# A change to a kernel

A Trainium2 kernel in Tile. Each change is traced through the code before it is run; then its result is given, and at the end why.

## The inputs

From the reference program:

~~~python
kernel_name = 'mk_adj_seq_d1_adj_256_870abe'
def setup_inputs(seed: int = 0):
    np.random.seed(seed)
    _w = jnp.asarray
    def _rec_inputs():
        import jax
        import jax.numpy as jnp
        _gk = jax.random.key(seed)
        x = -9.806e-05 + 1 * jax.random.normal(jax.random.fold_in(_gk, 1), (16, 1024, 256), jnp.float32)
        _a = jax.random.bernoulli(jax.random.fold_in(_gk, 2), 0.00390625, (1024, 1024))
        _a = jnp.logical_or(_a, jnp.swapaxes(_a, -1, -2))
        _a = jnp.logical_or(_a, jnp.eye(1024, dtype=bool))
        _af = _a.astype(jnp.float32)
        _af = _af * jax.random.uniform(jax.random.fold_in(_gk, 3), (1024, 1024), jnp.float32, 0.05, 0.189921)
        adj = _af
        return x, adj
    x, adj = _rec_inputs()
    def _L0_gnn_setup():
        import jax, jax.numpy as jnp
        import numpy as np
        B, C, D = (16, 128, 256)
        key = jax.random.key(seed)
        ks = jax.random.split(key, 12)
        s = 0.05
        return {'h_t': jax.random.normal(ks[0], (B, C, D), jnp.float32), 'A_a': jax.random.normal(ks[1], (C, C), jnp.float32) * s, 'A_m': jax.random.normal(ks[2], (C, C), jnp.float32) * s, 'W1': jax.random.normal(ks[3], (2 * D, D), jnp.float32) * s, 'b1': jax.random.normal(ks[4], (D,), jnp.float32) * s, 'W2': jax.random.normal(ks[5], (D, 1), jnp.float32) * s, 'b2': jax.random.normal(ks[6], (1,), jnp.float32) * s, 'Wa': jax.random.normal(ks[7], (D, D), jnp.float32) * s, 'ba': jax.random.normal(ks[8], (D,), jnp.float32) * s, 'Wm': jax.random.normal(ks[9], (D, D), jnp.float32) * s, 'bm': jax.random.normal(ks[10], (D,), jnp.float32) * s, 'beta1': jnp.float32(1.0), 'beta2': jnp.float32(1.0), 'beta3': jnp.float32(1.0)}
    _L0_gnn_all = _L0_gnn_setup()
    _L0_gnn_in = {k: v for k, v in _L0_gnn_all.items() if k in ('W1', 'b1', 'W2', 'b2', 'Wa', 'ba', 'Wm', 'bm', 'beta1', 'beta2', 'beta3', )}
    del _L0_gnn_all
    return {
        "x": x,
        "adj": adj,
        "L0_gnn_W1": _L0_gnn_in["W1"],
        "L0_gnn_b1": _L0_gnn_in["b1"],
        "L0_gnn_W2": _L0_gnn_in["W2"],
        "L0_gnn_b2": _L0_gnn_in["b2"],
        "L0_gnn_Wa": _L0_gnn_in["Wa"],
        "L0_gnn_ba": _L0_gnn_in["ba"],
        "L0_gnn_Wm": _L0_gnn_in["Wm"],
        "L0_gnn_bm": _L0_gnn_in["bm"],
        "L0_gnn_beta1": _L0_gnn_in["beta1"],
        "L0_gnn_beta2": _L0_gnn_in["beta2"],
        "L0_gnn_beta3": _L0_gnn_in["beta3"],
    }
~~~

## The kernel

This version passes the check below. Parts that the changes do not touch are left out, as marked.

~~~python
from contextlib import ExitStack
import concourse.bass as bass
import concourse.tile as tile
from concourse import bass_isa, mybir
from concourse._compat import with_exitstack
FP = mybir.dt.float32
FR = mybir.dt.float32r
I32 = mybir.dt.int32
AF = mybir.ActivationFunctionType
ALU = mybir.AluOpType
AX = mybir.AxisListType
P = 128
@with_exitstack
def kernel_body(
    ctx: ExitStack,
    tc: tile.TileContext,
    x: bass.AP,
    xT: bass.AP,
    adj: bass.AP,
    adjT: bass.AP,
    W1: bass.AP,
    b1: bass.AP,
# ... lines 23 to 32 left out
):
    nc = tc.nc
    B, N, D = x.shape
    NT = N // P
    DC = D // P
    GB = 4
    NG = B // GB
    GD = GB * D
    W = 64
    NW = P // W
    TW = 5
    E = TW * P
    S = 24
    U = W // 2
    V = 16
    FROM = [0, 11, 24, 37, 48]
    NEW = [0] + [v + V for v in FROM[:-1]]
    RC = 5 + S
    BIG = float(N * N)
    assert D == 256 and DC == 2 and NW == 2 and S % 8 == 0 and FROM[-1] + V == W and len(FROM) == TW
    const = ctx.enter_context(tc.tile_pool(name="const", bufs=1))
    dram = ctx.enter_context(tc.tile_pool(name="dram", bufs=1, space=bass.MemoryType.DRAM))
    table = [dram.tile([N, 2 * GD], FP, name=f"table{g}") for g in range(NG)]
    adj_flat = adjT.rearrange("v (u one) -> (v u) one", one=1)
    x_rows = x.rearrange("b n d -> n b d")
    xT_rows = xT.rearrange("b (c p) n -> p (b c) n", p=P)
    def load_rows(src, n, name, engine=nc.scalar, at_=None):
        t = const.tile([P, n], FP, name=name) if at_ is None else at_
        engine.dma_start(t, bass.AP(tensor=src.tensor, offset=src.offset, ap=[[0, P], [1, n]]))
        return t
    def load_weights(src, name, engine=nc.scalar):
        t = const.tile([P, DC, D], FP, name=name)
        engine.dma_start(t, src.rearrange("(c p) k -> p c k", p=P))
        return t
    w_u = load_weights(W1[0:D], "w_u")
    def fixed(shape, name, dt=FP):
        return const.tile(shape, dt, name=name)
    ones = fixed([P, 2], "ones")
    nc.vector.memset(ones[:, 0:1], 1.0)
    nc.vector.memset(ones[:, 1:2], -1.0)
    nc.scalar.activation(fixed([P, 2], "gated"), ones, AF.Sigmoid)
    ukey = fixed([P, N], "ukey")
    nc.vector.tensor_tensor_scan(ukey, ones[:, 0:1].to_broadcast([P, N]), ones[:, 1:2].to_broadcast([P, N]),
                                 float(N + 1), ALU.mult, ALU.add)
    upto = fixed([P, E], "upto")
    nc.vector.tensor_scalar(upto, ukey[:, :E], -1.0, float(N), ALU.mult, ALU.add)
    rows32 = fixed([P, 32], "rows32")
    nc.vector.transpose(rows32, upto[:, :32])
    row = rows32[:, 0:1]
    for q in range(1, P // 32):
        sl = slice(32 * q, 32 * q + 32)
        nc.vector.tensor_scalar(row[sl], row[sl], float(32 * q), None, ALU.add)
    late = fixed([P, 1], "late")
    nc.vector.tensor_scalar(late, row, float(W), None, ALU.is_ge)
    soon = fixed([P, 1], "soon")
    nc.vector.tensor_scalar(soon, row, float(W), None, ALU.is_lt)
    inw = fixed([P, 1], "inw")
    nc.vector.scalar_tensor_tensor(inw, late, -float(W), row, ALU.mult, ALU.add)
    bounds = fixed([P, 2, TW], "bounds")
    for j in range(TW):
        nc.gpsimd.memset(bounds[:, 0, j:j + 1], float(NEW[j]))
        nc.gpsimd.memset(bounds[:, 1, j:j + 1], float(FROM[j]))
    reached = fixed([P, TW], "reached")
    nc.vector.tensor_scalar(reached, bounds[:, 0, :], inw, None, ALU.is_le)
    start_ = fixed([P, TW], "start_")
    nc.vector.tensor_scalar(start_, upto[:, :TW], float(P), BIG, ALU.mult, ALU.add)
    nc.vector.tensor_tensor(start_, start_, reached, ALU.mult)
    nc.vector.tensor_scalar(start_, start_, -BIG, None, ALU.add)
    until = fixed([P, 1], "until")
    nc.vector.tensor_scalar(bounds[:, 1, :], bounds[:, 1, :], inw, None, ALU.is_le, ALU.add, accum_out=until)
    nc.vector.tensor_scalar(until, until, float(P), None, ALU.mult)
    place = fixed([P, TW, V], "place")
    for j in range(TW):
        nc.gpsimd.tensor_copy(place[:, j, :], upto[:, FROM[j]:FROM[j] + V])
    ident = fixed([P, P], "ident")
    nc.vector.tensor_scalar(ident, upto[:, :P], row, None, ALU.is_equal)
    slot, nth = fixed([P, E], "slot"), upto[:, :S]
    for j in range(TW):
        for half in range(2):
            nc.gpsimd.tensor_copy(
                slot[:, j * P + half * W:j * P + half * W + W].rearrange("p (e f g) -> p e f g", e=2, f=8),
                upto[:, j * P:(j + 1) * P].rearrange("p (e g half f) -> p half e f g", e=2, g=4, half=2)[:, half ^ j % 2])
    spot = fixed([P, 2], "spot")
    before = fixed([P, P], "before")
    for j in range(2):
        nc.vector.scalar_tensor_tensor(before, slot[:, j * P:(j + 1) * P], float(-j * P), ident, ALU.add, ALU.mult,
                                       accum_out=spot[:, j:j + 1])
    nc.vector.tensor_scalar(before, upto[:, :P], row, None, ALU.is_gt)
    nc.vector.tensor_scalar(before[:, W:], before[:, W:], late, None, ALU.mult)
    slot_of = fixed([P, NW, TW], "slot_of")
    for j in range(2):
        nc.vector.tensor_scalar(slot_of[:, 0, j::2], upto[:, j:TW:2], float(P), spot[:, j:j + 1], ALU.mult, ALU.add)
    nc.vector.tensor_copy(slot_of[:, 1, :], slot_of[:, 0, :])
    unit = fixed([P, P], "unit", FR)
    nc.vector.tensor_scalar(unit, upto[:, :P], 0.0, None, ALU.is_ge)
    edge = fixed([P, 1], "edge")
    nc.vector.tensor_scalar(edge, inw, 0.0, None, ALU.is_equal)
    def spread(parts, v):
        nc.vector.tensor_copy(parts, v)
        nc.vector.tensor_tensor(parts[W:], v[W:], parts[W:].bitcast(FP), ALU.subtract)
        nc.vector.tensor_scalar(parts, parts.bitcast(FP), edge, None, ALU.mult)
    b1_p = fixed([P, D], "b1_p", FR)
    bias_p = fixed([P, D], "bias_p", FR)
    uidx = const.tile([P, NT * NW, TW], I32, name="uidx")
    vidx = const.tile([P, NT * NW, TW], I32, name="vidx")
    val = const.tile([P, NT * NW, TW], FP, name="val")
    onehot = const.tile([P, NT * NW, TW, V], mybir.dt.bfloat16, name="onehot")
    whose = const.tile([P, NT * NW, E], mybir.dt.uint8, name="whose")
    thr = const.tile([P, NT], FP, name="thr")
    rest = const.tile([P, NT], FP, name="rest")
    nc.gpsimd.memset(val, 0.0)
    turns = const.tile([P, NT + 1], I32, name="turns")
    main = ctx.enter_context(ExitStack())
    gat = main.enter_context(tc.tile_pool(name="gat", bufs=1))
    one = main.enter_context(tc.tile_pool(name="one", bufs=1))
    big = main.enter_context(tc.tile_pool(name="big", bufs=2))
    hts = main.enter_context(tc.tile_pool(name="hts", bufs=1))
    wk = main.enter_context(tc.tile_pool(name="wk", bufs=3))
    lst = ExitStack()
    lists_done = lst.close
    lst = lst.enter_context(tc.tile_pool(name="lst", bufs=1))
    psc = main.enter_context(tc.tile_pool(name="psc", bufs=2, space=bass.MemoryType.PSUM))
    psa = main.enter_context(tc.tile_pool(name="psa", bufs=1, space=bass.MemoryType.PSUM))
    psm = main.enter_context(tc.tile_pool(name="psm", bufs=3, space=bass.MemoryType.PSUM))
    def small(name):
        return psm.tile([P, 512], FP, name="misc")
    def aside(vt):
        return psc.tile([P, GD], FP, name="pc") if vt < EARLY - 1 else small("pl")
    NF = 8
    at_slot, free = {}, list(range(NF))
    EARLY = 4
    fetched = []
    for i in range(NF):
        fetched.append(gat.tile([P, 2 * GD], FP, name=f"fetched{i}"))
    for unset in (fetched[NF - 3][:, :GD], fetched[NF - 2], fetched[NF - 1][:, GD:]):
        nc.gpsimd.memset(unset, 0.0)
    def lists(vt):
        key = fetched[vt + 1][:, :N] if vt < EARLY else lst.tile([P, N], FP, name="key", bufs=1)
        (nc.sync if vt < EARLY else nc.gpsimd).dma_start(key, adjT[vt * P:(vt + 1) * P, :])
        yield "load"
        R = lst.tile([P, RC], FP, name="R", bufs=4)
        top = R[:, 5:5 + S]
        count = lst.tile([P, 1], FP, name="count", bufs=4)
        unread = whose[:, vt * NW:(vt + 1) * NW, :].rearrange("p w e -> p (w e)")[:, :N]
        for c in range(0, N, N if vt < EARLY else N // 2):
            c = slice(c, c + (N if vt < EARLY else N // 2))
            nc.vector.scalar_tensor_tensor(key[:, c], key[:, c], 0.0, ukey[:, c], ALU.not_equal, ALU.mult)
            yield "op"
        yield "slot"
        nc.scalar.activation(unread, key, AF.Sign, accum_out=count)
        yield "cut"
        cand = lst.tile([P, N // P, 8], FP, name="cand", bufs=2)
        for c in range(N // P):
            nc.vector.max(cand[:, c, :], key[:, c * P:(c + 1) * P])
            if c < N // P - 1:
                yield "op"
        yield "cut"
        cut = lst.tile([P, 1], FP, name="cut", bufs=2)
        nc.vector.tensor_reduce(cut, cand[:, :, 7], AX.X, ALU.max)
        yield "op"
        keys = cand.rearrange("p c e -> p (c e)")
        nc.vector.scalar_tensor_tensor(keys, keys, cut, keys, ALU.is_ge, ALU.mult)
        yield "op"
        for s in range(0, S, 8):
            nc.vector.max(top[:, s:s + 8], keys)
            yield "op"
            if s + 8 < S:
                nc.vector.scalar_tensor_tensor(keys, keys, top[:, s + 7:s + 8], keys, ALU.is_lt, ALU.mult)
                yield "op"
        used = lst.tile([P, S], FP, name="used", bufs=4)
        nc.vector.tensor_scalar(used, top, 0.0, None, ALU.is_gt, ALU.add, accum_out=R[:, 0:1])
        yield "op"
        nc.vector.tensor_scalar(R[:, 2:3], row, float(N), float(vt * P * N), ALU.mult, ALU.add)
        yield "op"
        nc.vector.memset(R[:, 3:4], 1.0)
        yield "op"
        nc.vector.tensor_copy(R[:, 4:5], inw)
        yield "op"
        ahead_ = lst.tile([P, TW], FP, name="ahead", bufs=4)
        nc.vector.tensor_scalar(ahead_, reached, R[:, 0:1], None, ALU.mult)
        yield "step"
        pw = aside(vt)
        nc.tensor.matmul(pw[:, :TW], before, ahead_, start=True, stop=True)
        yield "wait"
        first = R[:, 1:2]
        from_ = lst.tile([P, TW], FP, name="from", bufs=4)
        nc.vector.tensor_tensor(from_, pw[:, :TW], start_, ALU.add)
        yield "op"
        nc.vector.tensor_reduce(first, from_, AX.X, ALU.max)
        yield "op"
        held = lst.tile([P, 1], FP, name="held", bufs=4)
        nc.vector.tensor_scalar(held, first, -1.0, until, ALU.mult, ALU.add)
        yield "op"
        nc.vector.tensor_scalar(held, held, 0.0, R[:, 0:1], ALU.max, ALU.min)
        yield "op"
        nc.vector.tensor_tensor(R[:, 0:1], held, first, ALU.add)
        yield "op"
        nc.vector.tensor_tensor(rest[:, vt:vt + 1], count, held, ALU.subtract)
        yield "cut"
        mark = lst.tile([P, E], FP, name="made", bufs=1)
        nc.vector.tensor_scalar(mark, slot, R[:, 0:1], None, ALU.is_lt)
        yield "op"
        none = lst.tile([P, 1], FP, name="none", bufs=4)
        nc.vector.tensor_scalar(none, held, 0.0, float(N + 1), ALU.is_equal, ALU.mult)
        yield "op"
        nc.vector.tensor_scalar(held, held, -1.0, None, ALU.add)
        yield "op"
        nc.vector.scalar_tensor_tensor(mark, slot, first, mark, ALU.is_ge, ALU.mult)
        yield "op"
        last = lst.tile([P, 1], FP, name="last", bufs=4)
        nc.vector.scalar_tensor_tensor(used, nth, held, top, ALU.is_equal, ALU.mult, accum_out=last)
        yield "op"
        nc.vector.tensor_tensor(thr[:, vt:vt + 1], last, none, ALU.add)
        yield "op"
        RR = lst.tile([P, NW, RC], FP, name="RR", bufs=2)
        few = lst.tile([P, E], mybir.dt.uint8, name="few", bufs=2)
        yield "slot"
        for w, mine in enumerate((soon, late)):
            nc.vector.tensor_scalar(RR[:, w, :], R, mine, None, ALU.mult)
        yield "step"
        nc.gpsimd.tensor_copy(few, mark)
        for w in range(NW):
            for h in range(2):
                nc.gpsimd.dma_start(whose[h * W:(h + 1) * W, vt * NW + w, :], few[w * W:(w + 1) * W])
        pe = aside(vt)
        for j in range(TW):
            nc.tensor.matmul(pe[:, j * NW * RC:(j + 1) * NW * RC], mark[:, j * P:(j + 1) * P],
                             RR.rearrange("p w r -> p (w r)"), start=True, stop=True)
        M = NW * TW
        L = lst.tile([P, M, RC], FP, name="L", bufs=2)
        nc.scalar.copy(L.rearrange("p (w j) r -> p w j r", w=NW),
                       pe[:, :M * RC].rearrange("p (j w r) -> p w j r", w=NW, r=RC))
        yield "wait"
        s_of = lst.tile([P, M], FP, name="s_of", bufs=2)
        nc.vector.tensor_tensor(s_of, slot_of.rearrange("p w j -> p (w j)"), L[:, :, 1], ALU.subtract)
        yield "op"
        eq = lst.tile([P, M, S], FP, name="eq", bufs=1)
        nc.vector.tensor_tensor(eq, nth.unsqueeze(1).to_broadcast([P, M, S]),
                                s_of.unsqueeze(2).to_broadcast([P, M, S]), ALU.is_equal)
        yield "op"
        nc.vector.tensor_tensor(eq, eq, L[:, :, 5:], ALU.mult)
        yield "op"
        k_of = lst.tile([P, M], FP, name="k_of", bufs=2)
        nc.vector.tensor_reduce(k_of, eq, AX.X, ALU.add)
        yield "op"
        sl = slice(vt * NW, (vt + 1) * NW)
        nc.vector.tensor_scalar(uidx[:, sl].rearrange("p w j -> p (w j)"), k_of, -1.0, float(N), ALU.mult, ALU.add)
        yield "op"
        nc.vector.tensor_tensor(k_of, L[:, :, 2], k_of, ALU.subtract)
        yield "op"
        nc.vector.scalar_tensor_tensor(k_of, L[:, :, 3], -BIG, k_of, ALU.mult, ALU.add)
        yield "op"
        nc.vector.tensor_scalar(vidx[:, sl].rearrange("p w j -> p (w j)"), k_of, BIG + N, None, ALU.add)
        yield "op"
        wanted.extend((i, j) for i in range(vt * NW, (vt + 1) * NW) for j in range(TW))
        yield "cut"
        col = L.rearrange("p (w j) r -> p w j r", w=NW)
        nc.vector.tensor_tensor(
            onehot[:, sl], place.unsqueeze(1).to_broadcast([P, NW, TW, V]),
            col[:, :, :, 4:5].to_broadcast([P, NW, TW, V]), ALU.is_equal)
    wanted = []
    def fetch_val(n):
        for i, j in wanted[:n]:
            nc.gpsimd.indirect_dma_start(
                out=val[:, i, j:j + 1], out_offset=None, in_=adj_flat,
                in_offset=bass.IndirectOffsetOnAxis(ap=vidx[:, i, j:j + 1], axis=0),
                bounds_check=N * N - 1, oob_is_err=False)
        del wanted[:n]
    longest = const.tile([P, NT], FP, name="longest")
    def count_rest():
        most = const.tile([P, 1], FP, name="most")
        nc.vector.tensor_reduce(most, longest, AX.X, ALU.max)
        nc.vector.tensor_copy(turns[:, :NT], longest)
        nc.vector.tensor_copy(turns[:, NT:], most)
    due = {}
    def after(step, f):
        due.setdefault(step, []).append(f)
    FIRST = 6
    order = [(g, vt) for some in (range(FIRST), range(FIRST, NT)) for g in range(2) for vt in some]
    again = [(g, vt) for g in range(2) for vt in range(FIRST, NT)]
    order += [(g, vt) for g in range(2, NG) for vt in range(NT)]
    hTs = {}
    NH = NT + 2
    def hT_places(pool, n, first=0):
        return [pool.tile([P, GB, DC, P], FP, name=f"hT{first + i}") for i in range(n)]
    hT_free = hT_places(hts, NH)
    def drop_hT(k, step=None):
        t = hTs.pop(k)
        if step is None:
            hT_free.append(t)
        else:
            after(step, lambda: hT_free.append(t))
    def load_hT(k, engine=nc.sync):
        g, nt = k
        hTs[k] = hT_free.pop(0)
        engine.dma_start(hTs[k].rearrange("p b c n -> p (b c) n"),
                         xT_rows[:, g * GB * DC:(g + 1) * GB * DC, nt * P:(nt + 1) * P])
    def load_halves(k, step):
        g, nt = k
        t = hTs[k] = hT_free.pop(0)
        for i in range(2):
            sl = slice(i * W, (i + 1) * W)
            after(step + i, lambda sl=sl: nc.gpsimd.dma_start(
                t[sl].rearrange("p b c n -> p (b c) n"),
                xT_rows[sl, g * GB * DC:(g + 1) * GB * DC, nt * P:(nt + 1) * P]))
    def copy_h(k, engine=nc.scalar):
        g, nt = k
        engine.dma_start(table[g][nt * P:(nt + 1) * P, GD:].rearrange("n (b d) -> n b d", b=GB),
                            x_rows[nt * P:(nt + 1) * P, g * GB:(g + 1) * GB, :])
    def half_product(p, hT, wt, h, begun):
        for bb in range(2):
            for i in range(DC):
                nc.tensor.matmul(p[:, bb * D:(bb + 1) * D], hT[:, 2 * h + bb, i, :], wt[:, i, :],
                                 start=(i == 0 and not begun), stop=(i == DC - 1), skip_group_check=begun)
    def add_row(p, parts):
        nc.tensor.matmul(p, unit, parts.unsqueeze(1).to_broadcast([P, 2, D]),
                         start=True, stop=False, skip_group_check=True)
    behind = []
    def copied(step, t, p):
        if step >= ROOM and step % T in BEHIND:
            behind.append((t, p))
        else:
            nc.scalar.copy(t, p)
    def rows(k, tab=None):
        g, nt = k
        for h in range(2):
            step = yield
            c = slice(2 * h * D, (2 * h + 2) * D)
            p = small("p")
            half_product(p, hTs[k], w_u, h, False)
            t = big.tile([P, 2 * D], FP, name=f"tab{h}") if tab is None else tab[:, c]
            copied(step, t, p)
# ... lines 365 to 371 left out
    def halves(k):
        X = cuts[k] = [big.tile([P, GD], FR, name="X", bufs=3)]
        if k >= APART:
            for h in range(2):
                step = yield
                c = slice(2 * h * D, (2 * h + 2) * D)
                p = small("p")
                add_row(p, b1_p)
                half_product(p, hTs[order[k]], w_v, h, True)
                nc.scalar.copy(X[0][:, c], p)
                step = yield
                nc.tensor.matmul(p, minus[0], X[0][:, c], start=False, stop=True, skip_group_check=True)
                if h == 0:
                    X.append(big.tile([P, GD], FR, name="X", bufs=3))
                copied(step, X[1][W:, c], X[0][W:, c].bitcast(FP))
                for w in range(NW):
                    copied(step, X[w][(1 - w) * W:(2 - w) * W, c], p[w * W:(w + 1) * W])
            return
        low = one.tile([P, GD], FP, name="low")
        for h in range(2):
            step = yield
            c = slice(2 * h * D, (2 * h + 2) * D)
            p = small("p")
            add_row(p, b1_p)
            half_product(p, hTs[order[k]], w_v, h, True)
            nc.scalar.copy(X[0][:, c], p)
            nc.scalar.copy(low[:, c], p)
        after(step + (2 if k else 1), lambda: nc.vector.tensor_tensor(low, low, X[0].bitcast(FP), ALU.subtract))
        step = yield
        X.append(big.tile([P, GD], FR, name="X", bufs=3))
        copied(step, X[1][W:], X[0][W:].bitcast(FP))
        for w in range(NW):
            step = yield
            copied(step, X[w][(1 - w) * W:(2 - w) * W], low[w * W:(w + 1) * W])
# ... lines 406 to 408 left out
    def do(step):
        for f in due.pop(step, ()):
            f()
    def go(gen, step):
        try:
            gen.send(step)
        except StopIteration:
            pass
    T = TW * NW
    BS = NG * NT
    EVS = 3
    ROOM, MORE, LISTS, AHEAD = 10, 3, 110, 14
    BEHIND = (5, 6, 7, 8)
    APART, minus = 24, []
    def where(n):
        k, s = divmod(n, T)
        w, j = divmod(s, TW)
        return k, *order[k], w, j
    def fetch(n):
        k, g, vt, w, j = where(n)
        at_slot[n] = free.pop(0)
        nc.gpsimd.indirect_dma_start(
            out=fetched[at_slot[n]], out_offset=None, in_=table[g],
            in_offset=bass.IndirectOffsetOnAxis(ap=uidx[:, vt * NW + w, j:j + 1], axis=0),
            bounds_check=N - 1, oob_is_err=False)
    def whole(pieces):
        return (said for said in pieces if said not in ("op", "slot"))
    made = [whole(lists(vt)) if vt < EARLY else lists(vt) for vt in range(NT)]
    turn = [(g, vt) for g in range(2) for vt in (*range(FIRST, NT), *range(FIRST))]
    tabs = [fetched[0][:, :GD], fetched[NF - 1][:, :GD], *(f[:, GD:] for f in fetched)]
    for i in range(NT):
        load_hT(turn[i])
        if i in (0, 1, 3, 5):
# ... lines 442 to 448 left out
    COPIES = 2
# ... lines 450 to 454 left out
    def load_mark(q):
        marks[q] = big.tile([P, E], FR, name="mark")
        nc.scalar.copy(marks[q], whose[:, order[q // NW][1] * NW + q % NW, :])
    def warm(times):
        acc = psa.tile([P, 2, D], FP, name="acc")
        for i in range(times):
            nc.tensor.matmul(acc, unit, b1_p.unsqueeze(1).to_broadcast([P, 2, D]), start=True, stop=True)
    m = 0
    piece = None
# ... lines 464 to 502 left out
    def scale_late():
        nc.vector.tensor_scalar(ba_b, ba_b, be2, None, ALU.mult)
        nc.vector.scalar_tensor_tensor(bias, bias, be3, ba_b, ALU.mult, ALU.add)
        spread(bias_p, bias)
        nc.vector.tensor_scalar(ba_c, ba_c, be2, None, ALU.mult)
        nc.vector.scalar_tensor_tensor(bias_c, bias_c, be3, ba_c, ALU.mult, ALU.add)
        nc.scalar.activation(w_a, w_a, AF.Copy, scale=be2)
        nc.scalar.activation(w_m, w_m, AF.Copy, scale=be3)
        hT_free.append(spare_)
    def expand(n):
        k, g, vt, w, j = where(n)
        pcs[n] = psc.tile([P, GD], FP, name="pc")
        for h in range(2):
            c = slice(2 * h * D, (2 * h + 2) * D)
            nc.tensor.matmul(pcs[n][:, c], marks[n // TW][:, j * P:(j + 1) * P], cuts[k][w][:, c],
                             start=True, stop=True)
    def left_adj(n):
        k, g, vt, w, j = where(n)
        i = vt * NW + w
        lefts[n] = wk.tile([P, 2 * GB - 1, V], FP, name="left", bufs=5)
        nc.scalar.activation(lefts[n][:, 1::GB, :],
                             onehot[:, vt * NW + w, j, :].unsqueeze(1).to_broadcast([P, GB // 2, V]),
                             AF.Copy, scale=val[:, vt * NW + w, j:j + 1])
    running = []
    def piece_of(r, n):
        said = next(r[0], None)
        if said is None:
            running.remove(r)
        else:
            r[1:] = said not in ("slot", "step"), n + {"load": 8, "wait": 2, "slot": 1, "step": 1}.get(said, 0)
    def fill(n, gap=True):
        for r in running:
            if r[1] == gap and r[2] <= n:
                piece_of(r, n)
                break
    def add(n):
        t = fetched[at_slot[n]][:, :GD]
        nc.vector.tensor_tensor(t, t, pcs.pop(n), ALU.add)
    def gate(n):
        t = fetched[at_slot[n]][:, :GD].rearrange("p (b d) -> p b d", b=GB)
        sc = wk.tile([P, GB], FP, name="sc")
# ... lines 544 to 547 left out
        gt = wk.tile([P, GB], FP, name="gt")
        nc.scalar.activation(gt, sc, AF.Sigmoid, bias=b2_b)
# ... lines 550 to 554 left out
    def aggregate(n):
        left, f = lefts.pop(n), fetched[at_slot[n]]
        i, r = divmod(n, 2)
        if r == 0:
            accs[i] = psa.tile([P, 2, D], FP, name="acc")
        for b in range(GB):
            nc.tensor.matmul(accs[i][b * 2 * V:(b + 1) * 2 * V, r, :],
                             left[:, 2 * b - b % 2:2 * b - b % 2 + 2].rearrange("p k v -> p (k v)"),
                             f[:, GD + b * D:GD + (b + 1) * D], start=(r == 0), stop=True, skip_group_check=True)
    def pair_end(i):
        evs[i] = one.tile([P, 2, D], FP, name=f"ev{i % EVS}")
        nc.scalar.copy(evs[i], accs.pop(i))
    def turn_over(k, w, q, step):
        if w == 0 and q == 0:
            LTs[k] = one.tile([P, GB, 2, DC, P], FP, name="LT")
        LT = LTs[k]
        apart = k == BS - 1 and w == NW - 1
        n = k * T + w * TW
        def turn(c, of, v0, v1):
            pt = small("pt").rearrange("p (k v) -> p k v", v=W)
            for j in of:
                i, r = divmod(n + j, 2)
                nc.tensor.matmul(pt[:, :, FROM[j]:FROM[j] + V], evs[i][:, r, c * P:(c + 1) * P], ident,
                                 is_transpose=True, start=(j == of[0]), stop=True, skip_group_check=True)
            copied(step, LT[:, :, :, c, w * W + v0:w * W + v1].rearrange("p b k v -> p (b k) v"), pt[:, :, v0:v1])
# ... lines 580 to 589 left out
        def times_h():
            m = LT.rearrange("p (b two) k c n -> p b (two k c) n", two=2)[:, :, DC:3 * DC, v]
            h = hTs[order[k]].rearrange("p (b two) c n -> p b (two c) n", two=2)[:, :, :, v]
            nc.vector.tensor_tensor(m, m, h, ALU.mult)
            if apart and q == 1:
                drop_hT(order[k])
        after(step + (1 if k == BS - 1 or w else 2), times_h)
    def block_end(k):
        g, vt = order[k]
# ... lines 599 to 602 left out
        for h in range(2):
# ... lines 604 to 616 left out
            o = big.tile([P, 2, D], FP, name="z", bufs=4)
# ... lines 618 to 624 left out
    def tail_rows(t, v, m, f):
        g, vt = order[BS - 1]
        for i in range(P // m):
            b = g * GB + i + (f * P // m if m == W else 0)
            yield hbs[BS - 1][i * m:(i + 1) * m, f, :], t[b, vt * P + v:vt * P + v + m, :]
    def tail(parts, step):
# ... lines 631 to 634 left out
        n = len(parts) * D
        nc.tensor.matmul(pz[:, :n], unit, bias_p.unsqueeze(1).to_broadcast([P, len(parts), D]),
                         start=True, stop=False, skip_group_check=True)
        for i, wt in enumerate((w_m, w_a)):
            for r in range(len(parts)):
                for d in range(DC):
                    for b in range(c):
                        bb = r * c + b
                        nc.tensor.matmul(pz[b * m:(b + 1) * m, r * D:(r + 1) * D], LT[:, bb, i if bb % 2 else 1 - i, d, v:v + m],
                                         wt[:, d, :], start=False, stop=(i == 1 and d == DC - 1), skip_group_check=True)
            if i == 0:
                step = yield
        def add():
            z = hb[:, f:f + len(parts), :]
            nc.vector.scalar_tensor_tensor(z, z, be1, pz[:, :n].rearrange("p (r d) -> p r d", d=D), ALU.mult, ALU.add)
            for part in parts:
                for i, (z, o) in enumerate(tail_rows(out, *part)):
                    (nc.scalar if i % 2 else nc.sync).dma_start(o, z)
        after(step + 1, add)
    advance = {0: (3,), 2: (3,), 4: (3,)}
    start_list = dict(zip((7, 14, 44, 82), range(EARLY, NT)))
    at, pending = {}, []
    def plan(blocks, ns):
        for k, pieces in zip(blocks, ns):
            pending.append((pieces[0], k))
            at.update((n, k) for n in pieces)
    plan(turn[NT:], ((2, 4), (8, 9), (10, 15), (19, 20), (25, 29), (30, 35), (39, 40), (45, 47)))
    for g, first in ((2, 60), (3, 140)):
        plan([(g, vt) for vt in range(NT)], ((first + 9 + 10 * i, first + 14 + 10 * i) for i in range(NT)))
    pending.extend((order.index(k) * T - T + 1, k) for k in again)
    pending.sort()
    begun = set(turn[:NT])
    end = ending = parts = piece = last = None
    def made_rows(n):
        nonlocal piece, last
        while pending and (pending[0][1] in hTs or hT_free and pending[0][0] - AHEAD <= n):
            k = pending.pop(0)[1]
# ... lines 672 to 676 left out
        if n in at:
            if at[n] != last:
                last = at[n]
                piece = rows(last)
                next(piece)
            go(piece, n)
# ... lines 683 to 722 left out
    def refill():
        nonlocal ahead
        while free and ahead < total:
            fetch(ahead)
            ahead += 1
    def gather_in(n):
        aggregate(n)
        free.append(at_slot.pop(n))
        refill()
        fetch_val(1 + (n % 3 == 0))
        if n % 2:
            ends.append(n // 2)
    def pair_ends():
        while ends:
            pair_end(ends.pop(0))
    done, ends = 0, []
    def gather_to(last_in):
        nonlocal done
        while done < min(last_in, total):
            gather_in(done)
            done += 1
    for n in range(total + 2):
# ... lines 745 to 752 left out
        if n >= ROOM:
            fill(n, False)
        if n < total - 3:
            products(n, k, s)
# ... lines 757 to 767 left out
        if n == 1:
            bias = load_rows(bm, D, "bias", nc.sync, spare[:, 1])
            ba_b = load_rows(ba, D, "ba_b", nc.sync, spare[:, 2])
            bias_c, ba_c = fixed([P, DC], "bias_c"), fixed([P, DC], "ba_c")
            nc.sync.dma_start(bias_c, bm.rearrange("(c p) -> p c", p=P))
            nc.sync.dma_start(ba_c, ba.rearrange("(c p) -> p c", p=P))
# ... lines 774 to 784 left out
        if n in start_list:
            running.append([made[start_list[n]], True, n])
            piece_of(running[-1], n)
        if n < ROOM:
            fill(n, False)
        if n == LISTS:
            assert not running and all(next(x, None) is None for x in made)
            lists_done()
            more = main.enter_context(tc.tile_pool(name="more", bufs=1))
            hT_free.extend(hT_places(more, MORE, NH))
            minus.append(more.tile([P, P], FR, name="minus"))
            nc.vector.tensor_scalar(minus[0], ident, -1.0, None, ALU.mult)
        if n == 120:
            nc.gpsimd.partition_all_reduce(longest, rest, P, bass_isa.ReduceOp.max)
            after(n + 12, count_rest)
    do(total + 2)
    assert not due and not hTs and all(next(x, None) is None for x in made)
    main.close()
    any_left = nc.values_load(turns[0:1, NT:NT + 1], min_val=0, max_val=N,
                              skip_runtime_bounds_check_because="a count of at most N")
    with tc.If(any_left > 0):
        with ExitStack() as s2:
            fb = s2.enter_context(tc.tile_pool(name="fb", bufs=1))
            fw = s2.enter_context(tc.tile_pool(name="fw", bufs=2))
            b1_f = load_rows(b1, D, "fb_b1", nc.sync, fb.tile([P, D], FP, name="fb_b1"))
            fps = s2.enter_context(tc.tile_pool(name="fps", bufs=1, space=bass.MemoryType.PSUM))
            for vt in range(NT):
                hb = fb.tile([P, B, D], FP, name="fb_h")
                nc.sync.dma_start(hb, x_rows[vt * P:(vt + 1) * P, :, :])
                pvb = fb.tile([P, B, D], FP, name="fb_pv")
                for b in range(B):
                    hT = fw.tile([P, DC, P], FP, name="fb_hT")
                    nc.sync.dma_start(hT, xT_rows[:, b * DC:(b + 1) * DC, vt * P:(vt + 1) * P])
                    pp = fps.tile([P, D], FP, name="fb_pp")
                    for c in range(DC):
                        nc.tensor.matmul(pp, hT[:, c, :], w_v[:, c, :], start=(c == 0), stop=(c == DC - 1))
                    nc.vector.tensor_tensor(pvb[:, b, :], pp, b1_f, ALU.add)
                adj_b = fb.tile([P, N], FP, name="fb_adj")
                nc.sync.dma_start(adj_b, adjT[vt * P:(vt + 1) * P, :])
                key = fb.tile([P, N], FP, name="fb_key")
                nc.vector.scalar_tensor_tensor(key, adj_b, 0.0, ukey, ALU.not_equal, ALU.mult)
                nc.vector.scalar_tensor_tensor(key, key, thr[:, vt:vt + 1], key, ALU.is_lt, ALU.mult)
                am = fb.tile([P, 2, B, D], FP, name="fb_am")
                nc.vector.memset(am, 0.0)
                f = fb.tile([P, 2 * GD], FP, name="fb_f")
                nc.vector.memset(f, 0.0)
                n_turns = nc.values_load(turns[0:1, vt:vt + 1], min_val=0, max_val=N,
                                         skip_runtime_bounds_check_because="a count of at most N")
                with tc.For_i(0, n_turns, 1):
                    top = fw.tile([P, 8], FP, name="fb_top")
                    nc.vector.max(top, key)
                    idx = fw.tile([P, 1], I32, name="fb_idx")
                    nc.vector.tensor_scalar(idx, top[:, 0:1], -1.0, float(N), ALU.mult, ALU.add)
                    v1 = fw.tile([P, 1], FP, name="fb_val")
                    pick = fw.tile([P, N], FP, name="fb_pick", bufs=1)
                    nc.vector.scalar_tensor_tensor(pick, ukey, top[:, 0:1], adj_b, ALU.is_equal, ALU.mult,
                                                   accum_out=v1)
                    nc.vector.scalar_tensor_tensor(key, key, top[:, 0:1], key, ALU.is_lt, ALU.mult)
                    for g in range(NG):
                        nc.gpsimd.indirect_dma_start(
                            out=f, out_offset=None, in_=table[g],
                            in_offset=bass.IndirectOffsetOnAxis(ap=idx, axis=0),
                            bounds_check=N - 1, oob_is_err=False)
                        sc = fw.tile([P, GB], FP, name="fb_sc")
                        for b in range(GB):
                            hid = fw.tile([P, D], FP, name="fb_hid")
                            nc.vector.tensor_tensor(hid, f[:, b * D:(b + 1) * D], pvb[:, g * GB + b, :], ALU.add)
                            nc.vector.scalar_tensor_tensor(hid, hid, 0.0, w2_b, ALU.max, ALU.mult,
                                                           accum_out=sc[:, b:b + 1])
                        wt = fw.tile([P, GB], FP, name="fb_wt")
                        nc.scalar.activation(wt, sc, AF.Sigmoid, bias=b2_b)
                        nc.vector.tensor_scalar(wt, wt, v1, None, ALU.mult)
                        for b in range(GB):
# ... lines 858 to 866 left out
                for b in range(B):
                    pt = fps.tile([P, 2, DC, P], FP, name="fb_pt")
                    lt = fw.tile([P, 2, DC, P], FP, name="fb_lt")
                    for k in range(2):
                        for c in range(DC):
                            nc.tensor.transpose(pt[:, k, c, :], am[:, k, b, c * P:(c + 1) * P], ident)
                    nc.vector.tensor_copy(lt, pt)
                    pz = fps.tile([P, D], FP, name="fb_pz")
                    for k, w in enumerate((w_m, w_a)):
                        for c in range(DC):
                            nc.tensor.matmul(pz, lt[:, k, c, :], w[:, c, :],
                                             start=(k == 0 and c == 0), stop=(k == 1 and c == DC - 1))
                    nc.vector.tensor_tensor(hb[:, b, :], pz, hb[:, b, :], ALU.add)
                nc.sync.dma_start(ob, hb)
_W = ["W1", "b1", "W2", "b2", "Wa", "ba", "Wm", "bm", "beta1", "beta2", "beta3"]
_OUTS = [((16, 1024, 256), "float32")]
def kernel(**inputs):
    import numpy as _np
    import concourse.bacc as _bacc
    import concourse.tile as _tile
    from concourse import mybir as _mybir
    from concourse.bass_utils import run_bass_kernel_spmd as _run
    nc = _bacc.Bacc("TRN2", target_bir_lowering=False, num_devices=1)
    x, adj = _np.asarray(inputs["x"]), _np.asarray(inputs["adj"])
    laid = {"x": x, "xT": x.transpose(0, 2, 1), "adj": adj, "adjT": adj.T}
# ... lines 892 to 895 left out
    for name, a in laid.items():
        a = _np.ascontiguousarray(a)
        arrays[f"in_{name}_dram"] = a
        args.append(nc.dram_tensor(f"in_{name}_dram", a.shape, _mybir.dt.from_np(a.dtype), kind="ExternalInput").ap())
    for i, (shape, dtype) in enumerate(_OUTS):
        dt = _mybir.dt.from_np(_np.dtype(dtype))
        args.append(nc.dram_tensor(f"out_{i}_dram", shape, dt, kind="ExternalOutput").ap())
# ... lines 903 to 907 left out
~~~

## The check

Each version is built for the chip and then run in the instruction-level simulator with its race detector on. The run must end, and the outputs must be finite and agree with the reference within bounds. A version can fail by a data race, a semaphore race, a deadlock, NaN or inf, wrong values, a read of memory that it has not written, or a refusal by the build. The simulator fills memory that was never written with NaN and refuses most reads of bytes that still belong to an earlier tile. Tile gives a tile its slot at its first write; tiles of one tag take their slots in the order in which the code first writes them, while other ready work may be reordered; a deadlock over slots is found when the kernel is built.

## Change 1, to the kernel above

~~~diff
--- before.py
+++ after.py
@@ -47,7 +47,7 @@
     V = 16
     FROM = [0, 11, 24, 37, 48]
     NEW = [0] + [v + V for v in FROM[:-1]]
-    RC = 5 + S
+    RC = 4 + S
     BIG = float(N * N)
     assert D == 256 and DC == 2 and NW == 2 and S % 8 == 0 and FROM[-1] + V == W and len(FROM) == TW
     const = ctx.enter_context(tc.tile_pool(name="const", bufs=1))
@@ -82,10 +82,10 @@
     for q in range(1, P // 32):
         sl = slice(32 * q, 32 * q + 32)
         nc.vector.tensor_scalar(row[sl], row[sl], float(32 * q), None, ALU.add)
-    late = fixed([P, 1], "late")
-    nc.vector.tensor_scalar(late, row, float(W), None, ALU.is_ge)
-    soon = fixed([P, 1], "soon")
-    nc.vector.tensor_scalar(soon, row, float(W), None, ALU.is_lt)
+    sides = fixed([P, NW], "sides")
+    nc.vector.tensor_scalar(sides[:, 0:1], row, float(W), None, ALU.is_lt)
+    nc.vector.tensor_scalar(sides[:, 1:2], row, float(W), None, ALU.is_ge)
+    late = sides[:, 1:2]
     inw = fixed([P, 1], "inw")
     nc.vector.scalar_tensor_tensor(inw, late, -float(W), row, ALU.mult, ALU.add)
     bounds = fixed([P, 2, TW], "bounds")
@@ -107,6 +107,10 @@
     ident = fixed([P, P], "ident")
     nc.vector.tensor_scalar(ident, upto[:, :P], row, None, ALU.is_equal)
     slot, nth = fixed([P, E], "slot"), upto[:, :S]
+    known = fixed([P, 3], "known")
+    nc.vector.tensor_scalar(known[:, 0:1], row, float(N), -BIG, ALU.mult, ALU.add)
+    nc.gpsimd.tensor_copy(known[:, 1:2], inw)
+    nc.gpsimd.memset(known[:, 2:3], float(N + 1))
     for j in range(TW):
         for half in range(2):
             nc.gpsimd.tensor_copy(
@@ -123,6 +127,7 @@
     for j in range(2):
         nc.vector.tensor_scalar(slot_of[:, 0, j::2], upto[:, j:TW:2], float(P), spot[:, j:j + 1], ALU.mult, ALU.add)
     nc.vector.tensor_copy(slot_of[:, 1, :], slot_of[:, 0, :])
+    nc.gpsimd.tensor_scalar(slot, slot, 0.5, None, ALU.add)
     unit = fixed([P, P], "unit", FR)
     nc.vector.tensor_scalar(unit, upto[:, :P], 0.0, None, ALU.is_ge)
     edge = fixed([P, 1], "edge")
@@ -140,6 +145,7 @@
     whose = const.tile([P, NT * NW, E], mybir.dt.uint8, name="whose")
     thr = const.tile([P, NT], FP, name="thr")
     rest = const.tile([P, NT], FP, name="rest")
+    taken = const.tile([P, NT], FP, name="taken")
     nc.gpsimd.memset(val, 0.0)
     turns = const.tile([P, NT + 1], I32, name="turns")
     main = ctx.enter_context(ExitStack())
@@ -166,20 +172,22 @@
         fetched.append(gat.tile([P, 2 * GD], FP, name=f"fetched{i}"))
     for unset in (fetched[NF - 3][:, :GD], fetched[NF - 2], fetched[NF - 1][:, GD:]):
         nc.gpsimd.memset(unset, 0.0)
+    Rs = [lst.tile([P, RC], FP, name=f"R{i}") for i in range(EARLY)]
+    for R in Rs:
+        nc.gpsimd.tensor_copy(R[:, 1:4], known)
     def lists(vt):
         key = fetched[vt + 1][:, :N] if vt < EARLY else lst.tile([P, N], FP, name="key", bufs=1)
         (nc.sync if vt < EARLY else nc.gpsimd).dma_start(key, adjT[vt * P:(vt + 1) * P, :])
         yield "load"
-        R = lst.tile([P, RC], FP, name="R", bufs=4)
-        top = R[:, 5:5 + S]
-        count = lst.tile([P, 1], FP, name="count", bufs=4)
+        R = Rs[vt % EARLY]
+        top = R[:, 4:]
         unread = whose[:, vt * NW:(vt + 1) * NW, :].rearrange("p w e -> p (w e)")[:, :N]
         for c in range(0, N, N if vt < EARLY else N // 2):
             c = slice(c, c + (N if vt < EARLY else N // 2))
             nc.vector.scalar_tensor_tensor(key[:, c], key[:, c], 0.0, ukey[:, c], ALU.not_equal, ALU.mult)
             yield "op"
         yield "slot"
-        nc.scalar.activation(unread, key, AF.Sign, accum_out=count)
+        nc.scalar.activation(unread, key, AF.Sign, accum_out=rest[:, vt:vt + 1])
         yield "cut"
         cand = lst.tile([P, N // P, 8], FP, name="cand", bufs=2)
         for c in range(N // P):
@@ -199,57 +207,42 @@
             if s + 8 < S:
                 nc.vector.scalar_tensor_tensor(keys, keys, top[:, s + 7:s + 8], keys, ALU.is_lt, ALU.mult)
                 yield "op"
-        used = lst.tile([P, S], FP, name="used", bufs=4)
-        nc.vector.tensor_scalar(used, top, 0.0, None, ALU.is_gt, ALU.add, accum_out=R[:, 0:1])
-        yield "op"
-        nc.vector.tensor_scalar(R[:, 2:3], row, float(N), float(vt * P * N), ALU.mult, ALU.add)
-        yield "op"
-        nc.vector.memset(R[:, 3:4], 1.0)
-        yield "op"
-        nc.vector.tensor_copy(R[:, 4:5], inw)
+        used = lst.tile([P, S + 1], FP, name="used", bufs=4)
+        many = lst.tile([P, 1], FP, name="many", bufs=4)
+        nc.vector.tensor_scalar(used[:, :S], top, 0.0, None, ALU.is_gt, ALU.add, accum_out=many)
         yield "op"
         ahead_ = lst.tile([P, TW], FP, name="ahead", bufs=4)
-        nc.vector.tensor_scalar(ahead_, reached, R[:, 0:1], None, ALU.mult)
+        nc.vector.tensor_scalar(ahead_, reached, many, None, ALU.mult)
         yield "step"
         pw = aside(vt)
-        nc.tensor.matmul(pw[:, :TW], before, ahead_, start=True, stop=True)
+        nc.tensor.matmul(pw[:, :TW], before, ahead_, start=True, stop=False)
+        nc.tensor.matmul(pw[:, :TW], ident, start_, start=False, stop=True)
         yield "wait"
-        first = R[:, 1:2]
-        from_ = lst.tile([P, TW], FP, name="from", bufs=4)
-        nc.vector.tensor_tensor(from_, pw[:, :TW], start_, ALU.add)
-        yield "op"
-        nc.vector.tensor_reduce(first, from_, AX.X, ALU.max)
-        yield "op"
-        held = lst.tile([P, 1], FP, name="held", bufs=4)
+        first = R[:, 0:1]
+        nc.vector.tensor_reduce(first, pw[:, :TW], AX.X, ALU.max)
+        yield "op"
+        held = taken[:, vt:vt + 1]
         nc.vector.tensor_scalar(held, first, -1.0, until, ALU.mult, ALU.add)
         yield "op"
-        nc.vector.tensor_scalar(held, held, 0.0, R[:, 0:1], ALU.max, ALU.min)
-        yield "op"
-        nc.vector.tensor_tensor(R[:, 0:1], held, first, ALU.add)
-        yield "op"
-        nc.vector.tensor_tensor(rest[:, vt:vt + 1], count, held, ALU.subtract)
+        nc.vector.tensor_scalar(held, held, 0.0, many, ALU.max, ALU.min)
+        yield "op"
+        span = lst.tile([P, 2], FP, name="span", bufs=4)
+        nc.vector.tensor_scalar(span[:, 0:1], held, 0.5, None, ALU.mult)
+        yield "op"
+        nc.vector.scalar_tensor_tensor(span[:, 1:2], held, -0.5, first, ALU.mult, ALU.subtract)
         yield "cut"
+        nc.vector.scalar_tensor_tensor(used, upto[:, :S + 1], held, R[:, 3:], ALU.is_equal, ALU.mult,
+                                       accum_out=thr[:, vt:vt + 1])
         mark = lst.tile([P, E], FP, name="made", bufs=1)
-        nc.vector.tensor_scalar(mark, slot, R[:, 0:1], None, ALU.is_lt)
-        yield "op"
-        none = lst.tile([P, 1], FP, name="none", bufs=4)
-        nc.vector.tensor_scalar(none, held, 0.0, float(N + 1), ALU.is_equal, ALU.mult)
-        yield "op"
-        nc.vector.tensor_scalar(held, held, -1.0, None, ALU.add)
-        yield "op"
-        nc.vector.scalar_tensor_tensor(mark, slot, first, mark, ALU.is_ge, ALU.mult)
-        yield "op"
-        last = lst.tile([P, 1], FP, name="last", bufs=4)
-        nc.vector.scalar_tensor_tensor(used, nth, held, top, ALU.is_equal, ALU.mult, accum_out=last)
-        yield "op"
-        nc.vector.tensor_tensor(thr[:, vt:vt + 1], last, none, ALU.add)
-        yield "op"
-        RR = lst.tile([P, NW, RC], FP, name="RR", bufs=2)
         few = lst.tile([P, E], mybir.dt.uint8, name="few", bufs=2)
         yield "slot"
-        for w, mine in enumerate((soon, late)):
-            nc.vector.tensor_scalar(RR[:, w, :], R, mine, None, ALU.mult)
+        nc.scalar.activation(mark, slot, AF.Abs, bias=span[:, 1:2])
+        nc.scalar.activation(mark, mark, AF.Sign, bias=span[:, 0:1], scale=-1.0)
+        nc.scalar.activation(mark, mark, AF.Relu)
         yield "step"
+        RR = lst.tile([P, NW, RC], FP, name="RR", bufs=2)
+        nc.gpsimd.tensor_tensor(RR, R.unsqueeze(1).to_broadcast([P, NW, RC]), sides.unsqueeze(2).to_broadcast([P, NW, RC]),
+                                ALU.mult)
         nc.gpsimd.tensor_copy(few, mark)
         for w in range(NW):
             for h in range(2):
@@ -264,13 +257,13 @@
                        pe[:, :M * RC].rearrange("p (j w r) -> p w j r", w=NW, r=RC))
         yield "wait"
         s_of = lst.tile([P, M], FP, name="s_of", bufs=2)
-        nc.vector.tensor_tensor(s_of, slot_of.rearrange("p w j -> p (w j)"), L[:, :, 1], ALU.subtract)
+        nc.vector.tensor_tensor(s_of, slot_of.rearrange("p w j -> p (w j)"), L[:, :, 0], ALU.subtract)
         yield "op"
         eq = lst.tile([P, M, S], FP, name="eq", bufs=1)
         nc.vector.tensor_tensor(eq, nth.unsqueeze(1).to_broadcast([P, M, S]),
                                 s_of.unsqueeze(2).to_broadcast([P, M, S]), ALU.is_equal)
         yield "op"
-        nc.vector.tensor_tensor(eq, eq, L[:, :, 5:], ALU.mult)
+        nc.vector.tensor_tensor(eq, eq, L[:, :, 4:], ALU.mult)
         yield "op"
         k_of = lst.tile([P, M], FP, name="k_of", bufs=2)
         nc.vector.tensor_reduce(k_of, eq, AX.X, ALU.add)
@@ -278,18 +271,16 @@
         sl = slice(vt * NW, (vt + 1) * NW)
         nc.vector.tensor_scalar(uidx[:, sl].rearrange("p w j -> p (w j)"), k_of, -1.0, float(N), ALU.mult, ALU.add)
         yield "op"
-        nc.vector.tensor_tensor(k_of, L[:, :, 2], k_of, ALU.subtract)
-        yield "op"
-        nc.vector.scalar_tensor_tensor(k_of, L[:, :, 3], -BIG, k_of, ALU.mult, ALU.add)
-        yield "op"
-        nc.vector.tensor_scalar(vidx[:, sl].rearrange("p w j -> p (w j)"), k_of, BIG + N, None, ALU.add)
+        nc.vector.tensor_tensor(k_of, L[:, :, 1], k_of, ALU.subtract)
+        yield "op"
+        nc.vector.tensor_scalar(vidx[:, sl].rearrange("p w j -> p (w j)"), k_of, BIG + N + vt * P * N, None, ALU.add)
         yield "op"
         wanted.extend((i, j) for i in range(vt * NW, (vt + 1) * NW) for j in range(TW))
         yield "cut"
         col = L.rearrange("p (w j) r -> p w j r", w=NW)
         nc.vector.tensor_tensor(
             onehot[:, sl], place.unsqueeze(1).to_broadcast([P, NW, TW, V]),
-            col[:, :, :, 4:5].to_broadcast([P, NW, TW, V]), ALU.is_equal)
+            col[:, :, :, 2:3].to_broadcast([P, NW, TW, V]), ALU.is_equal)
     wanted = []
     def fetch_val(n):
         for i, j in wanted[:n]:
@@ -795,6 +786,7 @@
             minus.append(more.tile([P, P], FR, name="minus"))
             nc.vector.tensor_scalar(minus[0], ident, -1.0, None, ALU.mult)
         if n == 120:
+            nc.vector.tensor_tensor(rest, rest, taken, ALU.subtract)
             nc.gpsimd.partition_all_reduce(longest, rest, P, bass_isa.ReduceOp.max)
             after(n + 12, count_rest)
     do(total + 2)
~~~

### Trace

1. The hunks, in order.
- `RC = 4 + S`: 29 becomes 28; sizes of `R`, `RR`, `L` and the `pe` columns.
- `sides` [P, 2] replaces `soon` and `late`; `late` is a view.
- `known` [P, 3]: `row*N - BIG`, `inw`, `N + 1`.
- `slot += 0.5` on GpSimd.
- New constant tile `taken` [P, NT].
- `Rs`: four tiles `R0..R3` in `lst`; columns 1:4 prefilled; `R = Rs[vt % EARLY]`; the Sign count goes to `rest`.
- `many`, wider `used`, second matmul into `pw`, reduce from PSUM, `span`, `thr` in one op, `mark` by three activations, `RR` on GpSimd.
- `L` columns renumbered; the `vidx` formula.
- `rest -= taken` at `n == 120`.

2. Is every column of `R` written before it is read? Column 0 is `first`, written by `tensor_reduce`. Columns 1:4 come from `known`, whose three columns are all written before the `Rs` loop. `top = R[:, 4:]` is 24 columns, filled by `max` at s = 0, 8, 16. `R[:, 3:]` has 25 = S + 1 columns, matching `used` and `upto[:, :S + 1]`. All 28 are covered.

3. Can list vt + 4 overwrite `R` before list vt has read it? The tile is now one object, so Tile orders accesses by program order. `start_list` starts vt 4, 5, 6, 7 at n = 7, 14, 44, 82. The last read of `R` is the `RR` product. The first write by list vt + 4 is `max(top...)`, some 15 pieces after its start. Lists 0..3 are driven by left-out lines. The printed `expand` needs `whose`, and `fetch` needs `uidx`, for order (0,0), (0,1), (0,2), (0,3) at n = 0, 10, 20, 30; both are written after the `RR` product. So lists 0, 2 and 3 are past `R` before n = 7, 44, 82. List 1 is past it by n = 10, before list 5 starts at 14. Closed by those numbers.

4. Does `pw` equal the old sum? `ident` is the identity, so the second matmul adds `start_[p, j]`. The first has `start=True` over 128 partitions and columns 0:5, the second accumulates on the same columns. The Trainium skill, "PSUM — Partial Sum Buffer", states that a matmul without the first flag adds where the bit is set, and warns that another group's first matmul in the same bank clears it. The two matmuls are adjacent with no yield, into a tile with its own bank. Values: `start_` is `j*128` where reached and `-BIG` = -2^20 elsewhere; `ahead_` sums are at most 64·24. All are integers below 2^24. VectorE reads one PSUM input, which is legal. `first` is unchanged.

5. Is `slot += 0.5` placed after its other readers? `slot[:, j*P:(j+1)*P]` is read for `spot` above the new line; `slot_of` uses `upto` and `spot`. The only later printed reader is the `Abs` activation. In place on SBUF from GpSimd, legal.

6. Does `mark` still mean `first <= s < first + held`? `span0 = held/2`; `span1 = -held/2 - first` (`held * -0.5`, then subtract `first`). The activation computes func(scale·in + bias), so step one gives |s + 0.5 - first - held/2|, step two sign(held/2 - that).
- first = 130, held = 5: s = 130 gives |-2| = 2, 0.5 > 0, mark 1. s = 134 gives 2, mark 1. s = 135 gives 3, -0.5, Relu 0. s = 129 gives 3, 0.
- held = 4: s = first gives 1.5 < 2, mark 1; s = first + 4 gives 2.5, 0.
- held = 0: the argument is at most -0.5, so no mark.
The argument is always an odd multiple of 0.5, never zero. The Trainium skill, "ScalarE: Activation LUTs", gives abs, sign and relu a 1 ULP budget and says the build places table loads. `Sign` already appears on this engine. The copy to uint8 `few` sees 0 or 1.

7. `thr`: `(upto == held) * R[:, 3:]`, summed. held = 0 picks column 3, N + 1, the old `none`. held = h picks `top[h-1]`, the old `last`. held ≤ `many` ≤ 24 lies within 0..24. All operands start at partition 0. Equal to the old value.

8. `vidx`. `L` holds the owning row's record, or zeros for an unowned slot. Owned: `row*N - BIG - k + BIG + N + vt*P*N` = `(vt*P + row)*N + (N - k)`, the old flat index. For vt = 7, row = 127, k = 1: 1023·1024 + 1023 = N² - 1. The matmul carries `row*N - BIG`, a multiple of 1024 of magnitude ≤ 2^20, exact. Unowned: `BIG + N + vt*P*N`, at most 1048576 + 1024 + 917504 < 2^24, above `bounds_check = N*N - 1`, so skipped as before; `val` keeps its memset 0. `onehot` reads column 2 = `inw`, `s_of` column 0 = `first`, `eq` columns 4: = `top`. Column 3 rides along unused. `pe` uses 5·56 = 280 columns, inside one bank.

9. `RR` on GpSimd: output [P, 2, 28], inputs SBUF broadcasts of `R` and `sides`, no PSUM. w = 0 multiplies by `is_lt`, w = 1 by `is_ge`, matching the old `(soon, late)`. Its neighbours on GpSimd are the `few` copy and the `whose` DMAs, with tracked dependencies; `R` columns from GpSimd and VectorE are ordered by Tile.

10. `rest` and `taken`. Each list writes its column of both; the assert at `n == LISTS` = 110 shows all eight finished. The subtraction at 120 precedes `partition_all_reduce`. `held` is no longer decremented, so `taken` holds the true count. Both tiles are in `const`, alive after `lists_done()`.

11. Do interleaved lists deadlock on `made` (bufs=1)? `mark` is first written after "slot" and its last readers (`few` copy, matmuls) come in the next piece, after "step". For vt ≥ 4, list 5 is held behind list 4 by `key` (bufs=1) and `fill` serves `running` in order; list 4's two pieces are one step apart while list 5 trails by many. For vt < 4, `whole` drops "slot", and the old code wrote `mark` between the same "cut" and "step". `span` and `many` have four slots; `RR` and `few` are written and read within one piece.

12. Does the changed piece count break the schedule? The non-"op" yields seen through `whole` are unchanged: load, cut, cut, step, wait, cut, step, wait, cut. Late lists lose "op" pieces, so they end no later: list 7 from 82 still meets the assert at 110, and list 4 still precedes block k = 4. After the third "cut" the piece now holds the `thr` op and yields "slot", so the engine split holds. The driving lines for early lists and `products` are left out. Space shrinks or grows by a few hundred bytes.

13. Weighing. The arithmetic of `mark`, `thr`, `vidx` and `rest` matches the old values; no unwritten read was found. The riskiest new access is the shared `Rs[vt % EARLY]`, closed by `start_list = dict(zip((7, 14, 44, 82), ...))` against the block order in step 3. Lesser risks are slot contention on `made` and a build objection to a new operand form. The forecast is a pass.

Verdict before the run: it passes the check (chance of passing: 77 in 100).

### Result

The version passed the check. It also gave the right result on a Trainium2 chip.

## Why change 1 passed

A near version failed with a data race:

~~~text
PsumBankConflict: PSUM bank conflict (core 0): PE WRITE(pc_367) and the earlier PE WRITE(pc_367) both use PSUM bank 2, partitions 0-31, and nothing orders them: the earlier instruction is PE instruction #39 and engine PE is only synchronized with PE instructions through #30. PSUM collision: two Tensor Engine matmuls from different row tiles (stationary operands at SBUF partitions 0 and 64, tiling mode 64x128) write the same PSUM bank quadrant (partitions 0-127 and 0-127) without ordering. The PE array runs different row tiles of one tiling mode concurrently; on trn2 this is NRT error 1004 (PSUM_COLLISION) at 4 or more fp32 columns per matmul and silently wrong sums at 1-2 columns.
[cut]
~~~

From that version to this one:

~~~diff
--- before.py
+++ after.py
@@ -83,8 +83,8 @@
         sl = slice(32 * q, 32 * q + 32)
         nc.vector.tensor_scalar(row[sl], row[sl], float(32 * q), None, ALU.add)
-    late = fixed([P, 1], "late")
-    nc.vector.tensor_scalar(late, row, float(W), None, ALU.is_ge)
-    soon = fixed([P, 1], "soon")
-    nc.vector.tensor_scalar(soon, row, float(W), None, ALU.is_lt)
+    sides = fixed([P, NW], "sides")
+    nc.vector.tensor_scalar(sides[:, 0:1], row, float(W), None, ALU.is_lt)
+    nc.vector.tensor_scalar(sides[:, 1:2], row, float(W), None, ALU.is_ge)
+    late = sides[:, 1:2]
     inw = fixed([P, 1], "inw")
     nc.vector.scalar_tensor_tensor(inw, late, -float(W), row, ALU.mult, ALU.add)
@@ -241,4 +241,7 @@
         nc.scalar.activation(mark, mark, AF.Relu)
         yield "step"
+        RR = lst.tile([P, NW, RC], FP, name="RR", bufs=2)
+        nc.gpsimd.tensor_tensor(RR, R.unsqueeze(1).to_broadcast([P, NW, RC]), sides.unsqueeze(2).to_broadcast([P, NW, RC]),
+                                ALU.mult)
         nc.gpsimd.tensor_copy(few, mark)
         for w in range(NW):
@@ -247,8 +250,6 @@
         pe = aside(vt)
         for j in range(TW):
-            for w in range(NW):
-                v = slice(w * W, (w + 1) * W)
-                nc.tensor.matmul(pe[:, (j * NW + w) * RC:(j * NW + w + 1) * RC], mark[v, j * P:(j + 1) * P], R[v],
-                                 start=True, stop=True)
+            nc.tensor.matmul(pe[:, j * NW * RC:(j + 1) * NW * RC], mark[:, j * P:(j + 1) * P],
+                             RR.rearrange("p w r -> p (w r)"), start=True, stop=True)
         M = NW * TW
         L = lst.tile([P, M, RC], FP, name="L", bufs=2)
~~~

The most fragile place is the group of matmuls into `pe`, all in one PSUM bank. The near version split them by half: `mark[v, j * P:(j + 1) * P]` against `R[v]`, with `v` starting at partition 0 or 64. The message names that shape: stationary operands at partitions 0 and 64, tiling mode 64x128, both writing bank 2. The tile `pc_367` is `pe`: `aside(vt)` returns a tile named "pc" for `vt < EARLY - 1`, the other printed matmuls into such a tile, those of `pw` and `expand`, span 128 partitions, and no other matmul differs between the two versions.

The rule comes from the message and from the Trainium skill, "PSUM — Partial Sum Buffer", which agree: unordered TensorE writes from different row tiles of one tiling mode into one bank and quadrant collide, with error 1004 at 4 or more fp32 columns. Each of those matmuls wrote `RC` = 28 columns.

This version, like the kernel before the change, separates the halves in the data. `RR` is `R` times `sides`, so copy 0 is zero on partitions 64 to 127 and copy 1 on partitions 0 to 63. Each matmul then takes `mark[:, j * P:(j + 1) * P]` over all 128 partitions and writes 2·28 = 56 columns, 280 in five matmuls. No second row tile exists.

The trace in hindsight. Steps 6 to 8 decided the forecast: the recounts of `mark`, `thr` and `vidx` hold. Step 9 confirmed the `RR` masks, and step 8 counted 280 columns of `pe`, but neither asked whether the matmuls sharing that bank use one row tile, the hazard the near version met. Step 4 left the same question unasked for the two `pw` matmuls; both span 128 partitions. Steps 3 and 12 rested on left-out driving lines, and step 11 guessed how lists 4 and 5 interleave. The result settles the reuse of `Rs`, the slot of `made` and the new operand forms; the chip run supports the exactness assumed in steps 6 and 8.

To carry over. When a change rewrites the operands of matmuls that share one PSUM tile, check the start partition and height of each stationary operand. Halves at partitions 0 and 64 are different row tiles and, in one tiling mode with nothing ordering them, collide in one bank and quadrant, whereas a zero-masked operand contracted over all 128 partitions keeps one row tile.
